# A change to a kernel

A Trainium2 kernel in Tile for eight cores. Each change is traced through the code before it is run; then its result is given, and at the end why.

## The inputs

From the reference program:

~~~python
kernel_name = 'mk_adaln_d1_jaxref_r4_de4731'
~~~

The reference program's inputs, by name, type and shape, before any split over the cores:

~~~text
L0_attn_x: bfloat16 [4, 1024, 512]
L0_attn_qn_g: bfloat16 [512]
L0_attn_qn_b: bfloat16 [512]
L0_attn_kvn_g: bfloat16 [512]
L0_attn_kvn_b: bfloat16 [512]
L0_attn_Wq: bfloat16 [512, 512]
L0_attn_bq: bfloat16 [512]
L0_attn_Wkv: bfloat16 [512, 1024]
L0_attn_bkv: bfloat16 [1024]
L0_attn_Wo: bfloat16 [512, 512]
L0_attn_bo: bfloat16 [512]
L0_attn_ln_g: bfloat16 [32]
L0_attn_ln_b: bfloat16 [32]
L0_ffn_w_gate: bfloat16 [2048, 512]
L0_ffn_w_up: bfloat16 [2048, 512]
L0_ffn_w_down: bfloat16 [512, 2048]
L0_c: bfloat16 [4, 512]
L0_wmod: bfloat16 [512, 3072]
~~~

## The kernel

This version passes the check below.

~~~python
from contextlib import ExitStack
import numpy as np
import ml_dtypes
import concourse.bass as bass
from concourse import mybir
from concourse.libnrt import (
    TRN2_NUM_CORES_PER_NODE,
    PhysicalAddress,
    get_dma_mask_from_physical,
    logical_to_physical_core_id,
)
from concourse.kernels.custom_comms.operand import DstId, remote_transfer
BF = mybir.dt.bfloat16
F32 = mybir.dt.float32
I32 = mybir.dt.int32
ALU = mybir.AluOpType
AF = mybir.ActivationFunctionType
ET = mybir.EngineType
ALL = [list(range(8))]
NODE = TRN2_NUM_CORES_PER_NODE
SHIFT = 36.0
GOOD = 8 * 8192 - 0.5
SCALE = 32.0 ** -0.5
def input_shard_spec():
    b = ("core_a", "core_b")
    e = ("core_a", "core_b", "hbm")
    return {
        "L0_attn_x": (b, None, None),
        "L0_ffn_w_gate": (e, None),
        "L0_ffn_w_up": (e, None),
        "L0_ffn_w_down": (None, e),
    }
def _tables():
    bf = ml_dtypes.bfloat16
    f = np.float32
    ident = np.eye(128, dtype=f)
    blk = np.kron(np.eye(4, dtype=f), np.ones((32, 32), f))
    cen = ident - blk / 32.0
    rot = np.zeros((128, 128), f)
    for i in range(64):
        rot[2 * i, 2 * i + 1] = -1.0
        rot[2 * i + 1, 2 * i] = 1.0
    cr = cen @ rot
    sel = np.kron(np.eye(4, dtype=f), np.ones((32, 1), f))
    selb = np.zeros((128, 512), f)
    for h in range(64):
        selb[h, 32 * (h % 16):32 * (h % 16) + 32] = 1.0
    consts = np.concatenate([ident, cen.T, cr.T, sel, selb], axis=1).astype(bf)
    freq = (np.arange(0, 32, 2, dtype=f) / f(32)) * np.log(f(30000.0)).astype(f)
    trig, mask = [], []
    for p in range(2):
        pos = (2 * np.arange(512) + p).astype(f)
        ang = (pos[:, None] * freq[None, :]).astype(f).astype(np.float64)
        ang = np.tile(np.repeat(ang, 2, axis=1), (1, 4)).T
        k = np.arange(128)[:, None]
        q = np.arange(128)[None, :]
        own = (k <= q).astype(f)
        oth = (k <= q).astype(f) if p == 1 else (k < q).astype(f)
        trig.append(np.concatenate([np.cos(ang), np.sin(ang)], axis=1))
        mask.append(np.concatenate([own, oth], axis=1))
    core = np.zeros((8, 4, 132), f)
    for r in range(8):
        core[r, r // 2, 0:128] = 1.0
        core[r, :, 128] = 0.25 if r in (0, 1, 6, 7) else 0.0
        core[r, :, 129] = 1.0 if r in (4, 5) else 0.0
    return consts, np.concatenate(trig, axis=0).astype(f), np.concatenate(mask, axis=0).astype(bf), core.reshape(32, 132)
def _phys(arm, rank):
    me = arm.logical
    return logical_to_physical_core_id(me - me % 8 + rank, arm.node_id_4, trn_type="TRN2")
def _send(cc, arm, rank, sem, src, dst):
    pd = _phys(arm, rank)
    mask = get_dma_mask_from_physical(arm.pa.phys, pd)
    pa = PhysicalAddress.from_phys(pd)
    cc.remote_dma_fused([remote_transfer(
        dst_ids=[DstId(rid=pa.rid, pnc=pa.pnc)], dma_engine_mask=mask,
        remote_sem=sem.sem, src=src, dst=dst)])
def _nmask(arm, src_rank, dst_rank):
    return bin(get_dma_mask_from_physical(_phys(arm, src_rank), _phys(arm, dst_rank))).count("1")
def kernel(tc, ins, outs):
    nc = tc.nc
    I = {k[3:]: v[:] for k, v in ins.items()}
    PE, V, S, G, SY = nc.tensor, nc.vector, nc.scalar, nc.gpsimd, nc.sync
    consts_np, trig_np, mask_np, core_np = _tables()
    d_const = nc.inline_tensor(consts_np, name="tab_const")
    d_trig = nc.inline_tensor(trig_np, name="tab_trig")
    d_mask = nc.inline_tensor(mask_np, name="tab_mask")
    d_core = nc.inline_tensor(core_np, name="tab_core")
    pid = nc.sync.partition_id()
    par = pid % 2
    PSUM = bass.MemoryType.PSUM
    with ExitStack() as es:
        pool = es.enter_context(tc.sbuf_pool(name="sb", bufs=1))
        wk = es.enter_context(tc.sbuf_pool(name="wk", bufs=2))
        psa = es.enter_context(tc.tile_pool(name="psa", bufs=3, space=PSUM))
        psv = es.enter_context(tc.tile_pool(name="psv", bufs=1, space=PSUM))
        pss = es.enter_context(tc.tile_pool(name="pss", bufs=2, space=PSUM))
        def sb(name, shape, dt=BF):
            return pool.tile(shape, dt, name=name)
        def pA(shape=(128, 512), dt=F32):
            return psa.tile(list(shape), dt, name="pa", tag="pa")
        def pS(shape=(128, 2, 512), dt=F32):
            return pss.tile(list(shape), dt, name="ps", tag="ps")
        x_sb = sb("x_sb", [128, 4, 512])
        rows = sb("rows", [40, 128])
        cst = sb("cst", [128, 900])
        trig = sb("trig", [128, 2, 512], F32)
        mtab = sb("mtab", [128, 2, 128])
        wm = sb("wm", [128, 4, 1024])
        wms = sb("wms", [128, 4, 256])
        core = sb("core", [4, 132], F32)
        wq = sb("wq", [128, 4, 512])
        wkk = sb("wkk", [128, 4, 512])
        wv = sb("wv", [128, 4, 512])
        wo = sb("wo", [128, 4, 512])
        wgu = sb("wgu", [128, 2, 2, 512])
        wg, wu = wgu[:, 0], wgu[:, 1]
        wd = sb("wd", [128, 4, 256])
        brow = sb("brow", [1, 1024])
        mine = sb("mine", [128, 3072])
        ev = [sb(f"ev{i}", [128, 8, 1024]) for i in range(3)]
        KV = 4 * 256 + 2 * 528
        kv = [sb(f"kv{f}", [128, KV]) for f in range(2)]
        kvr = [sb(f"kvr{f}", [128, KV]) for f in range(2)]
        fl_s = sb("fl_s", [1, 16], F32)
        fl_r = sb("fl_r", [1, 8, 16], F32)
        mm_s = sb("mm_s", [4, 2, 256])
        mm_r = sb("mm_r", [4, 8, 2, 256])
        ys = nc.dram_tensor("ys_gather", [4, 4, 128, 2, 512], BF, kind="Internal")
        ys2 = nc.dram_tensor("ys_again", [4, 4, 128, 2, 512], BF, kind="Internal")
        cc = es.enter_context(tc.collective(
            replica_groups=ALL, shared_outs=[*[e[:] for e in ev], *[k[:] for k in kvr], mm_r[:], fl_r[:], ys[:], ys2[:]], sems=12))
        with tc.manual_schedule(engines={ET.PE, ET.Activation, ET.DVE, ET.SP}):
            def v4(ap):
                return ap.rearrange("(k p) -> k p", p=128)
            G.dma_start(out=rows[0:16, :], in_=I["c"].rearrange("b (k p) -> (b k) p", p=128))
            SY.dma_start(out=cst[:], in_=d_const[:, :])
            wmv = I["wmod"].rearrange("(k p) n -> p k n", p=128)
            SY.dma_start(out=wm[:, :, 512:1024], in_=wmv[:, :, 512:1024])
            SY.dma_start(out=core[:], in_=d_core[bass.ds(pid * 4, 4), :])
            SY.dma_start(out=x_sb[:], in_=I["attn_x"][0].rearrange("(j p two) d -> p j (two d)", j=4, two=2)[:, :, bass.ds(par * 512, 512)])
            SY.dma_start(out=wm[:, :, 0:512], in_=wmv[:, :, 0:512])
            wkvv = I["attn_Wkv"].rearrange("(k p) n -> p k n", p=128)
            for i, n in enumerate(["attn_qn_g", "attn_qn_b", "attn_kvn_g", "attn_kvn_b", "attn_bq"]):
                G.dma_start(out=rows[16 + 4 * i:20 + 4 * i, :], in_=v4(I[n]))
            G.dma_start(out=rows[36:40, :], in_=v4(I["attn_bkv"][0:512]))
            lnrow = sb("lnrow", [2, 128])
            for i, n in enumerate(["attn_ln_g", "attn_ln_b"]):
                G.dma_start(out=lnrow[i:i + 1, :].rearrange("o (a d) -> o a d", a=4), in_=I[n].unsqueeze(0).unsqueeze(0).to_broadcast([1, 4, 32]))
            SY.dma_start(out=wg, in_=I["ffn_w_gate"].rearrange("(h p) d -> p h d", p=128))
            SY.dma_start(out=wu, in_=I["ffn_w_up"].rearrange("(h p) d -> p h d", p=128))
            SY.dma_start(out=wkk[:], in_=wkvv[:, :, 0:512])
            SY.dma_start(out=wd[:], in_=I["ffn_w_down"].rearrange("(k p) n -> p k n", p=128))
            SY.dma_start(out=wq[:], in_=I["attn_Wq"].rearrange("(k p) n -> p k n", p=128))
            SY.dma_start(out=trig[:], in_=d_trig[bass.ds(par * 128, 128), :].rearrange("p (c t) -> p c t", c=2))
            SY.dma_start(out=wv[:], in_=wkvv[:, :, 512:1024])
            SY.dma_start(out=wms[:], in_=wmv[:, :, bass.ds(pid * 256 + 1024, 256)])
            SY.dma_start(out=mtab[:], in_=d_mask[bass.ds(par * 128, 128), :].rearrange("p (c t) -> p c t", c=2))
            G.dma_start(out=brow[:, 0:512], in_=I["attn_bkv"][512:1024].unsqueeze(0))
            G.dma_start(out=brow[:, 512:1024], in_=I["attn_bo"].unsqueeze(0))
            SY.dma_start(out=wo[:], in_=I["attn_Wo"].rearrange("(k p) n -> p k n", p=128))
            ident = cst[:, 0:128]
            cenT = cst[:, 128:256]
            crT = cst[:, 256:384]
            sel = cst[:, 384:388]
            selb = cst[0:64, 388:900]
            ones_r = sb("ones_r", [1, 128])
            V.memset(ones_r[:], 1.0)
            for f in range(2):
                V.memset(kv[f][:, 1024:KV].rearrange("p (j h e) -> p j h e", j=2, h=16)[:, :, :, 32:33], 1.0)
            st1 = sb("st1", [128, 4, 2], F32)
            st2 = sb("st2", [128, 4, 2], F32)
            h_sb = sb("h_sb", [128, 4, 512])
            hnT = sb("hnT", [128, 4, 512])
            ca1 = sb("ca1", [128, 512])
            sa = sb("sa", [128, 512])
            c16 = sb("c16", [128, 16], F32)
            s_hi = sb("s_hi", [128, 4, 4])
            s_lo = sb("s_lo", [128, 4, 4])
            sbb = sb("sbb", [128, 4, 128])
            onehot = sb("onehot", [4, 128])
            nshift = sb("nshift", [128, 1], F32)
            V.memset(nshift[:], -SHIFT)
            ones_c = sb("ones_c", [128, 1], F32)
            V.memset(ones_c[:], 1.0)
            ones_cb = sb("ones_cb", [128, 1])
            V.memset(ones_cb[:], 1.0)
            V.memset(fl_s[:], 0.0)
            def stats(j, src, st):
                bs = wk.tile([128, 6], F32, name="bs")
                V.bn_stats(out=bs[:], in_=src[:, j, :])
                V.bn_aggr(out=st[:, j, :], in_=bs[:])
            def rsq_steps(v, y, t, it=2):
                V.tensor_scalar(out=t[:].bitcast(I32), in0=v.bitcast(I32), scalar1=1, scalar2=None, op0=ALU.logical_shift_right)
                yield
                V.tensor_scalar(out=y[:].bitcast(I32), in0=t[:].bitcast(I32), scalar1=-1.0, scalar2=float(0x5F3759DF), op0=ALU.mult, op1=ALU.add)
                yield
                for _ in range(it):
                    V.tensor_tensor(out=t[:], in0=y[:], in1=y[:], op=ALU.mult)
                    yield
                    V.scalar_tensor_tensor(out=t[:], in0=t[:], scalar=-0.5, in1=v, op0=ALU.mult, op1=ALU.mult)
                    yield
                    V.scalar_tensor_tensor(out=y[:], in0=t[:], scalar=1.5, in1=y[:], op0=ALU.add, op1=ALU.mult)
                    yield
            def run(*gens):
                gens = list(gens)
                while gens:
                    for g in list(gens):
                        try:
                            next(g)
                        except StopIteration:
                            gens.remove(g)
            def chain(*gens):
                for g in gens:
                    yield from g
            def rstd4(st, nm):
                v = wk.tile([128, 4], F32, name="rsv")
                y, t = sb("rs_y" + nm, [128, 4], F32), sb("rs_t" + nm, [128, 4], F32)
                V.tensor_scalar(out=v[:], in0=st[:, :, 1], scalar1=1e-5, scalar2=0.0, op0=ALU.add, op1=ALU.add)
                return y, rsq_steps(v[:], y, t)
            pc = pA((128, 16), BF)
            PE.transpose(pc[:], rows[0:16, :], ident[0:16, 0:16])
            pob = pA((128, 4), F32)
            ohc = sb("ohc", [128, 4], F32)
            V.tensor_copy(out=c16[:], in_=pc[:])
            th = sb("th", [128, 16], F32)
            S.activation(out=th[:], in_=c16[:], func=AF.Tanh, scale=0.5)
            V.tensor_copy(out=onehot[:], in_=core[:, 0:128])
            PE.matmul(pob[:], lhsT=onehot[:], rhs=ident[0:4, 0:4], start=True, stop=True)
            sl = sb("sl", [128, 16], F32)
            sown = sb("sown", [128, 4, 4], F32)
            sown1 = sb("sown1", [128, 4], F32)
            shv = s_hi[:].rearrange("p k b -> p b k")
            V.scalar_tensor_tensor(out=sl[:], in0=th[:], scalar=1.0, in1=c16[:], op0=ALU.add, op1=ALU.mult)
            V.tensor_copy(out=ohc[:], in_=pob[:])
            V.tensor_scalar(out=shv, in0=sl[:].rearrange("p (b k) -> p b k", b=4), scalar1=0.5, scalar2=0.0, op0=ALU.mult, op1=ALU.add)
            stats(0, x_sb, st1)
            V.tensor_tensor(out=sown[:], in0=s_hi[:], in1=ohc[:].unsqueeze(1).to_broadcast([128, 4, 4]), op=ALU.mult)
            V.reduce_sum(out=sown1[:], in_=sown[:], axis=mybir.AxisListType.X)
            V.tensor_copy(out=sbb[:], in_=sown1[:].unsqueeze(2).to_broadcast([128, 4, 128]))
            for j in range(1, 4):
                stats(j, x_sb, st1)
            r1, g1 = rstd4(st1, "a")
            run(g1)
            V.scalar_tensor_tensor(out=s_lo[:].rearrange("p k b -> p b k"), in0=sl[:].rearrange("p (b k) -> p b k", b=4), scalar=0.5, in1=shv, op0=ALU.mult, op1=ALU.subtract)
            for m, dst in ((1, ca1), (0, sa)):
                p = pA()
                for k in range(4):
                    PE.matmul(p[:], lhsT=sbb[:, k, :], rhs=wm[:, k, 512 * m:512 * m + 512], start=k == 0, stop=k == 3)
                if m == 1:
                    S.add(out=dst[:], in_=p[:], add=1.0)
                else:
                    S.copy(out=dst[:], in_=p[:])
            for j in (3, 0, 1, 2):
                V.tensor_scalar(out=h_sb[:, j], in0=x_sb[:, j], scalar1=st1[:, j, 0:1], scalar2=r1[:, j:j + 1], op0=ALU.subtract, op1=ALU.mult)
            G.tensor_tensor(out=h_sb[:, 3], in0=h_sb[:, 3], in1=ca1[:], op=ALU.mult)
            G.tensor_tensor(out=h_sb[:, 3], in0=h_sb[:, 3], in1=sa[:], op=ALU.add)
            colt = sb("colt", [128, 26], F32)
            pc = pA((128, 48), BF)
            PE.transpose(pc[:, 0:40], rows[0:40, :], ident[0:40, 0:40])
            PE.transpose(pc[:, 40:42], lnrow[:], ident[0:2, 0:2])
            V.tensor_copy(out=colt[:], in_=pc[:, 16:42])
            qg, qb, kg, kb = (colt[:, 4 * i:4 * i + 4] for i in range(4))
            lng, lnb = colt[:, 24:25], colt[:, 25:26]
            qkb = sb("qkb", [128, 2, 4])
            V.tensor_copy(out=qkb[:, 0], in_=qb)
            V.tensor_copy(out=qkb[:, 1], in_=kb)
            for h in range(2):
                pt = pA((128, 1024), BF)
                for n, w in enumerate((wg, wu)):
                    for k in range(4):
                        PE.transpose(pt[:, n * 512 + k * 128:n * 512 + k * 128 + 128], w[:, h, 128 * k:128 * k + 128], ident)
                S.copy(out=mine[:, 1024 * h:1024 * h + 1024], in_=pt[:])
            for j in range(4):
                if j < 3:
                    V.tensor_tensor(out=h_sb[:, j], in0=h_sb[:, j], in1=ca1[:], op=ALU.mult)
                    V.tensor_tensor(out=h_sb[:, j], in0=h_sb[:, j], in1=sa[:], op=ALU.add)
                stats(j, h_sb, st2)
            waits = []
            pt = pA((128, 1024), BF)
            for h in range(2):
                for k in range(4):
                    PE.transpose(pt[:, h * 512 + k * 128:h * 512 + k * 128 + 128], wd[:, k, 128 * h:128 * h + 128], ident)
            S.mul(out=mine[:, 2048:3072], in_=pt[:], mul=0.5)
            for i in range(3):
                n = cc.remote_dma_broadcast_einops(ev[i][:], mine[:, 1024 * i:1024 * i + 1024], remote_sem=cc.sems[7 + i], repeat="R p f -> S p R f")
                waits.append((cc.sems[7 + i], n, ev[i][:]))
            pb = pA((128, 8), F32)
            bqk = sb("bqk", [128, 8], F32)
            for g in range(4):
                for k in range(4):
                    PE.matmul(pb[:, 4 + g:5 + g], lhsT=wkk[:, k, 128 * g:128 * g + 128], rhs=qkb[:, 1, k:k + 1], start=k == 0, stop=k == 3)
            for k in range(4):
                G.tensor_scalar(out=wkk[:, k], in0=wkk[:, k], scalar1=kg[:, k:k + 1], scalar2=0.0, op0=ALU.mult, op1=ALU.add)
            for g in range(4):
                for k in range(4):
                    PE.matmul(pb[:, g:g + 1], lhsT=wq[:, k, 128 * g:128 * g + 128], rhs=qkb[:, 0, k:k + 1], start=k == 0, stop=k == 3)
            for k in range(4):
                G.tensor_scalar(out=wq[:, k], in0=wq[:, k], scalar1=qg[:, k:k + 1], scalar2=0.0, op0=ALU.mult, op1=ALU.add)
            bv2 = sb("bv2", [1, 512])
            def v_prep():
                pv = pA((1, 512), F32)
                for k in range(4):
                    PE.matmul(pv[:], lhsT=qkb[:, 1, k:k + 1], rhs=wv[:, k, :], start=k == 0, stop=False)
                PE.matmul(pv[:], lhsT=ones_r[:, 0:1], rhs=brow[:, 0:512], start=False, stop=True)
                S.copy(out=bv2[:], in_=pv[:])
                for k in range(4):
                    G.tensor_scalar(out=wv[:, k], in0=wv[:, k], scalar1=kg[:, k:k + 1], scalar2=0.0, op0=ALU.mult, op1=ALU.add)
            v_prep()
            if True:
                pm = pA((4, 256), F32)
                for i in range(8):
                    PE.matmul(pm[:], lhsT=(s_hi if i < 4 else s_lo)[:, i % 4, :], rhs=wms[:, i % 4, :], start=i == 0, stop=i == 7)
                m0 = wk.tile([4, 256], F32, name="xh")
                m1 = wk.tile([4, 256], F32, name="xh")
                m2 = wk.tile([4, 256], F32, name="m2", bufs=1)
                S.copy(out=m0[:], in_=pm[:])
            r2, g2_ = rstd4(st2, "b")
            run(g2_)
            for j in range(4):
                hn = wk.tile([128, 512], BF, name="hn")
                V.tensor_scalar(out=hn[:], in0=h_sb[:, j], scalar1=st2[:, j, 0:1], scalar2=r2[:, j:j + 1], op0=ALU.subtract, op1=ALU.mult)
                pt = pA((128, 4, 128), BF)
                for k in range(4):
                    PE.transpose(pt[:, k, :], hn[:, 128 * k:128 * k + 128], ident)
                S.copy(out=hnT[:, :, 128 * j:128 * j + 128], in_=pt[:])
            V.tensor_tensor(out=bqk[:], in0=pb[:], in1=colt[:, 16:24], op=ALU.add)
            ep = sb("ep", [128, 4], F32)
            V.tensor_tensor(out=ep[:], in0=st2[:, :, 0], in1=st2[:, :, 0], op=ALU.mult)
            V.tensor_tensor(out=ep[:], in0=ep[:], in1=st2[:, :, 1], op=ALU.add)
            V.tensor_scalar(out=ep[:], in0=ep[:], scalar1=1e-20, scalar2=512.0 * SCALE / 1e-5, op0=ALU.max, op1=ALU.mult)
            V.reciprocal(out=ep[:], in_=ep[:])
            def mod_dve():
                V.tensor_scalar(out=m1[:], in0=m0[:], scalar1=0.0, scalar2=2.0, op0=ALU.is_ge, op1=ALU.mult)
                V.scalar_tensor_tensor(out=m2[:], in0=m0[:], scalar=-1.0, in1=m0[:], op0=ALU.mult, op1=ALU.max)
                V.tensor_scalar(out=m2[:], in0=m2[:], scalar1=core[:, 128:129], scalar2=0.0, op0=ALU.max, op1=ALU.add)
                V.tensor_scalar(out=m1[:], in0=m1[:], scalar1=-1.0, scalar2=0.0, op0=ALU.add, op1=ALU.add)
                V.tensor_tensor(out=m0[:], in0=m1[:], in1=m2[:], op=ALU.mult)
                V.tensor_scalar(out=m0[:], in0=m0[:], scalar1=core[:, 129:130], scalar2=0.0, op0=ALU.add, op1=ALU.add)
                V.tensor_copy(out=mm_s[:, 0], in_=m0[:])
                V.tensor_tensor(out=mm_s[:, 1], in0=m0[:], in1=mm_s[:, 0], op=ALU.subtract)
                n0 = cc.remote_dma_broadcast_einops(mm_r[:].rearrange("p r c n -> p r (c n)"), mm_s[:].rearrange("p c n -> p (c n)"), remote_sem=cc.sems[0], repeat="R p f -> S p R f")
                waits.append((cc.sems[0], n0, mm_r[:]))
                yield
            run(mod_dve())
            qT = sb("qT", [128, 4, 512])
            kTv = [kv[f][:, 0:1024].rearrange("p (g t) -> p g t", g=4) for f in range(2)]
            vAv = [kv[f][:, 1024:KV].rearrange("p (j h e) -> p j h e", j=2, h=16) for f in range(2)]
            kTr = [kvr[f][:, 0:1024].rearrange("p (g t) -> p g t", g=4) for f in range(2)]
            vAr = [kvr[f][:, 1024:KV].rearrange("p (j h e) -> p j h e", j=2, h=16) for f in range(2)]
            Q = {}
            def proj(w, f):
                wt, off = (wkk, 4) if w == "k" else (wq, 0)
                t0 = 256 * f
                t1 = wk.tile([128, 4, 256], BF, name="t1")
                t2 = wk.tile([128, 4, 256], BF, name="t2")
                tr = [trig[:, c, t0:t0 + 256].unsqueeze(1).to_broadcast([128, 2, 256]) for c in range(2)]
                for gp in range(2):
                    pa = pA((128, 2, 256))
                    A = wk.tile([128, 2, 256], F32, name="Aqk", bufs=3)
                    for g in (2 * gp, 2 * gp + 1):
                        for k in range(4):
                            PE.matmul(pa[:, g % 2], lhsT=wt[:, k, 128 * g:128 * g + 128], rhs=hnT[:, k, t0:t0 + 256], start=k == 0, stop=k == 3)
                    for g in (2 * gp, 2 * gp + 1):
                        S.activation(out=A[:, g % 2], in_=pa[:, g % 2], func=AF.Identity, bias=bqk[:, off + g:off + g + 1])
                    G.tensor_tensor(out=t2[:, 2 * gp:2 * gp + 2], in0=A[:], in1=tr[1], op=ALU.mult)
                    V.tensor_tensor(out=t1[:, 2 * gp:2 * gp + 2], in0=A[:], in1=tr[0], op=ALU.mult)
                Q[w, f] = (t1, t2)
                yield
            def rot(w, f):
                t1, t2 = Q[w, f]
                pr = pS((128, 4, 256))
                if f == 0:
                    rc = wk.tile([128, 4, 256], F32, name="rc" + w, bufs=1)
                elif w == "k":
                    rc = wgu[:].rearrange("p a b d -> p (a b d)").bitcast(F32).rearrange("p (g t) -> p g t", g=4)
                else:
                    rc = wkk[:].rearrange("p a d -> p (a d)").bitcast(F32).rearrange("p (g t) -> p g t", g=4)
                sq = wk.tile([128, 4, 256], BF, name="sq" + w, bufs=1)
                for gp in range(2):
                    PE.matmul(pr[:, 2 * gp:2 * gp + 2], lhsT=cenT, rhs=t1[:, 2 * gp:2 * gp + 2], start=True, stop=False)
                    PE.matmul(pr[:, 2 * gp:2 * gp + 2], lhsT=crT, rhs=t2[:, 2 * gp:2 * gp + 2], start=False, stop=True)
                S.activation(out=sq[:], in_=pr[:], func=AF.Square)
                S.copy(out=rc[:], in_=pr[:])
                Q[w, f] = (rc, sq)
                yield
            def var(f):
                pq = pA((128, 2, 2, 16))
                vv = wk.tile([128, 2, 2, 16], F32, name="vv", bufs=1)
                for i, w in enumerate("kq"):
                    rc, sq = Q[w, f]
                    for j in range(2):
                        for g in range(4):
                            PE.matmul(pq[:, j, i, 4 * g:4 * g + 4], lhsT=sq[:, g, 128 * j:128 * j + 128], rhs=sel, start=True, stop=True)
                V.scalar_tensor_tensor(out=vv[:].rearrange("p j w h -> p j (w h)"), in0=pq[:].rearrange("p j w h -> p j (w h)"), scalar=1.0 / 32.0,
                                       in1=ep[:, 2 * f:2 * f + 2].unsqueeze(2).to_broadcast([128, 2, 32]), op0=ALU.mult, op1=ALU.add)
                y = wk.tile([128, 2, 2, 16], F32, name="rs_yqk", bufs=1)
                t = wk.tile([128, 2, 2, 16], F32, name="rs_tqk", bufs=1)
                yield from (rsq_steps(vv[:].rearrange("p j w h -> p (j w h)"), y[:].rearrange("p j w h -> p (j w h)"), t[:].rearrange("p j w h -> p (j w h)")))
                rr = wk.tile([128, 2, 2, 2, 16], BF, name="rr", bufs=1)
                V.tensor_copy(out=rr[:, :, :, 0, :], in_=y[:])
                V.tensor_tensor(out=rr[:, :, :, 1, :], in0=y[:], in1=rr[:, :, :, 0, :], op=ALU.subtract)
                Q["rr", f] = rr
                yield
            def bct(f):
                rr = Q["rr", f]
                prr = pA((64, 2, 128), BF)
                for j in range(2):
                    PE.transpose(prr[:, j, :], rr[:, j].rearrange("p w c h -> p (w c h)"), ident)
                rrT = wk.tile([64, 256], BF, name="rrT", bufs=1)
                V.tensor_copy(out=rrT[:], in_=prr[:].rearrange("h j t -> h (j t)"))
                Q["rrT", f] = rrT
                yield
            def scale(w, f):
                rrT, rc = Q["rrT", f], Q[w, f][0]
                o = 0 if w == "k" else 32
                t0 = 256 * f
                for gp in range(2):
                    pg = pA((128, 2, 256))
                    for g2 in range(2):
                        g = 2 * gp + g2
                        PE.matmul(pg[:, g2], lhsT=selb[o:o + 32, 128 * g:128 * g + 128], rhs=rrT[o:o + 32, :], start=True, stop=True, tile_position=(o, 0))
                    if w == "k":
                        V.scalar_tensor_tensor(out=kTv[f][:, 2 * gp:2 * gp + 2, :], in0=pg[:], scalar=lng, in1=rc[:, 2 * gp:2 * gp + 2], op0=ALU.mult, op1=ALU.mult)
                    else:
                        q_ = wk.tile([128, 2, 256], F32, name="Aqk", bufs=3)
                        V.scalar_tensor_tensor(out=q_[:], in0=pg[:], scalar=lng, in1=rc[:, 2 * gp:2 * gp + 2], op0=ALU.mult, op1=ALU.mult)
                        V.tensor_scalar(out=qT[:, 2 * gp:2 * gp + 2, t0:t0 + 256], in0=q_[:], scalar1=lnb, scalar2=0.0, op0=ALU.add, op1=ALU.add)
                    yield
            def v_gen(f):
                for j in range(2):
                    pa = pA()
                    for k in range(4):
                        PE.matmul(pa[:], lhsT=hnT[:, k, 256 * f + 128 * j:256 * f + 128 * j + 128], rhs=wv[:, k, :], start=k == 0, stop=False)
                    PE.matmul(pa[:], lhsT=ones_r[:], rhs=bv2[:], start=False, stop=True)
                    S.copy(out=vAv[f][:, j, :, 0:32], in_=pa[:].rearrange("p (h e) -> p h e", h=16))
                    yield
            def exchange(f):
                for arm in tc.SwitchCoreId([ET.Pool], n=NODE):
                    r = arm.logical % 8
                    _send(cc, arm, r ^ 1, cc.sems[1 + f], kv[f][:], kvr[f][:])
                    cc.wait_inc(cc.sems[1 + f], _nmask(arm, r ^ 1, r), acquire=[kvr[f][:]])
                yield
            ga = sb("ga", [128, 512], F32)
            gb = sb("gb", [128, 512], F32)
            cbsb = sb("cbsb", [128, 8], F32)
            x2 = sb("x2", [128, 4, 512], F32)
            def mod_rest():
                for s0, dst in ((0, ga), (6, gb)):
                    p = pA()
                    for c in range(2):
                        PE.matmul(p[:], lhsT=onehot[:], rhs=mm_r[:, s0:s0 + 2, c, :], start=c == 0, stop=c == 1)
                    S.copy(out=dst[:], in_=p[:])
                    yield
                pc = pA((128, 8))
                for i in range(8):
                    s0 = (4 if i < 4 else 2) + (i % 4) // 2
                    for c in range(2):
                        PE.matmul(pc[:, i:i + 1], lhsT=mm_r[:, s0, c, 128 * (i % 2):128 * (i % 2) + 128], rhs=onehot[:, 0:1], start=c == 0, stop=c == 1)
                V.tensor_copy(out=cbsb[:], in_=pc[:])
                yield
            lall = sb("lall", [128, 4, 2, 8], F32)
            h2T = h_sb
            def normalise(po, hh, atok, l):
                ao = wk.tile([128, 8, 33], F32, name="ao")
                V.tensor_copy(out=ao[:], in_=po[:])
                V.reciprocal(out=l, in_=ao[:, :, 32])
                V.tensor_tensor(out=atok[:, :, 2 * hh:2 * hh + 2, :].rearrange("p g r e -> p r g e"),
                                in0=ao[:, :, 0:32].rearrange("p (r g) e -> p r g e", r=2),
                                in1=l.rearrange("p (r g) -> p r g", r=2).unsqueeze(3).to_broadcast([128, 2, 4, 32]), op=ALU.mult)
            def out_proj(jq, atok):
                pt = pA((128, 4, 128), BF)
                for g in range(4):
                    PE.transpose(pt[:, g, :], atok[:, g].rearrange("p r e -> p (r e)"), ident)
                aT = wk.tile([128, 4, 128], BF, name="aT")
                V.tensor_copy(out=aT[:], in_=pt[:])
                yield
                yield
                pa = pA()
                for g in range(4):
                    PE.matmul(pa[:], lhsT=aT[:, g, :], rhs=wo[:, g, :], start=g == 0, stop=False)
                PE.matmul(pa[:], lhsT=ones_r[:], rhs=brow[:, 512:1024], start=False, stop=True)
                tf = wk.tile([128, 512], F32, name="Aqk", bufs=3)
                V.tensor_tensor(out=tf[:], in0=pa[:], in1=ga[:], op=ALU.mult)
                V.tensor_tensor(out=x2[:, jq], in0=tf[:], in1=x_sb[:, jq], op=ALU.add)
                yield jq
            def attn(jqs):
                units = [(jq, hh) for jq in jqs for hh in range(2)]
                state = {}
                todo = []
                def av(job):
                    jq, hh, n, n_kb, s, j, pt = job
                    if n == 0:
                        state["po"] = psv.tile([128, 8, 33], F32, name="po", tag="pv")
                    po = state["po"]
                    vt = (vAv, vAr)[s][j // 2]
                    for rr in range(2):
                        for g in range(4):
                            PE.matmul(po[:, rr * 4 + g, :], lhsT=pt[:, rr, g, :], rhs=vt[:, j % 2, 4 * g + 2 * hh + rr, :],
                                      start=n == 0 and rr == 0 and g == 0, stop=n == n_kb - 1 and rr == 1 and g == 3, skip_group_check=True)
                    if n == n_kb - 1:
                        if hh == 0:
                            state["atok"] = wk.tile([128, 4, 4, 32], BF, name="hn")
                        normalise(po, hh, state["atok"], lall[:, jq, hh, :])
                        if hh == 1:
                            state["out"] = out_proj(jq, state["atok"])
                masks = []
                def mask(pt, s):
                    pv_ = pt[:].rearrange("p r g q -> p (r g) q")
                    V.tensor_tensor(out=pv_, in0=pv_, in1=mtab[:, s, :].unsqueeze(1).to_broadcast([128, 8, 128]), op=ALU.mult)
                def out_step():
                    if "out" in state:
                        try:
                            return next(state["out"])
                        except StopIteration:
                            del state["out"]
                for jq, hh in units:
                    kbs = [(s, j) for j in range(jq, -1, -1) for s in (0, 1)]
                    for n, (s, j) in enumerate(kbs):
                        kt = (kTv, kTr)[s][j // 2]
                        ps = pS()
                        for g in range(4):
                            for rr in range(2):
                                r = 2 * hh + rr
                                PE.matmul(ps[:, rr, 128 * g:128 * g + 128], lhsT=kt[32 * r:32 * r + 32, g, 128 * (j % 2):128 * (j % 2) + 128],
                                          rhs=qT[32 * r:32 * r + 32, g, 128 * jq:128 * jq + 128], start=True, stop=True, tile_position=(32 * r, 0))
                        pt = wk.tile([128, 2, 4, 128], BF, name="pt", bufs=6)
                        S.activation(out=pt[:].rearrange("p r g q -> p r (g q)"), in_=ps[:], func=AF.Exp, scale=SCALE, bias=nshift[:])
                        if j == jq:
                            masks.append((pt, s))
                        todo.append((jq, hh, n, len(kbs), s, j, pt))
                        done = out_step()
                        if len(todo) > (3 if jq else 1):
                            av(todo.pop(0))
                        while len(masks) > (1 if jq and j == jq else 0):
                            mask(*masks.pop(0))
                        yield done
                while masks:
                    mask(*masks.pop(0))
                while todo:
                    done = out_step()
                    av(todo.pop(0))
                    yield done
                while "out" in state:
                    yield out_step()
            def ln2(j):
                st = wk.tile([128, 2], F32, name="st3")
                bs = wk.tile([128, 6], F32, name="bs")
                V.bn_stats(out=bs[:], in_=x2[:, j])
                V.bn_aggr(out=st[:], in_=bs[:])
                yield
                v = wk.tile([128, 1], F32, name="rsv2")
                r, t = wk.tile([128, 1], F32, name="rs_y2"), wk.tile([128, 1], F32, name="rs_t2")
                V.tensor_scalar(out=v[:], in0=st[:, 1:2], scalar1=1e-5, scalar2=0.0, op0=ALU.add, op1=ALU.add)
                for i, _ in enumerate(rsq_steps(v[:], r, t)):
                    if i % 4 == 3:
                        yield
                xh = wk.tile([128, 512], BF, name="xh")
                V.tensor_scalar(out=xh[:], in0=x2[:, j], scalar1=st[:, 0:1], scalar2=r[:], op0=ALU.subtract, op1=ALU.mult)
                for _ in range((1, 2, 2, 8)[j]):
                    yield
                pt = pA((128, 4, 128), BF)
                for g in range(4):
                    PE.transpose(pt[:, g, :], xh[:, 128 * g:128 * g + 128], ident)
                for g in range(4):
                    V.tensor_scalar(out=h2T[:, g, 128 * j:128 * j + 128], in0=pt[:, g, :], scalar1=cbsb[:, g:g + 1], scalar2=cbsb[:, 4 + g:5 + g], op0=ALU.mult, op1=ALU.add)
                yield
            ov = outs[0][:].rearrange("b (j t) d -> j b (t d)", j=4)
            oi = outs[0][0].rearrange("(j p two) d -> j two p d", j=4, two=2)
            def store(jt, y):
                SY.dma_start(out=oi[jt, 0], in_=hnT[:, jt])
                SY.dma_start(out=oi[jt, 1], in_=y[jt, 0, :, 1, :])
                SY.dma_start(out=ov[jt, 1:4], in_=y[jt, 1:4].rearrange("b p two d -> b (p two d)"))
            def some(g, n):
                for _ in range(n):
                    try:
                        next(g)
                    except StopIteration:
                        return
                    yield
            def send_y(jt, sem):
                for arm in tc.SwitchCoreId([ET.Pool, ET.SP], n=NODE):
                    r = arm.logical % 8
                    if r:
                        _send(cc, arm, 0, cc.sems[sem], hnT[:, jt], ys[jt, r // 2, :, r % 2, :])
                    else:
                        cc.wait_inc(cc.sems[sem], sum(_nmask(arm, q, 0) for q in range(1, 8)), acquire=[ys[jt]])
                        store(jt, ys)
            gTv = wm[:].rearrange("p k (a t) -> p (k a) t", t=256)
            wide = {"on": False, "n": 0}
            def ffn(jt, send=True):
                gT = gTv[:, :, 128 * (jt % 2):128 * (jt % 2) + 128]
                pend = []
                def gate():
                    for u, tt, pp in pend:
                        V.scalar_tensor_tensor(out=tt[:], in0=tt[:], scalar=1.0, in1=pp[:, 0, :], op0=ALU.add, op1=ALU.mult)
                        V.tensor_tensor(out=gT[:, u:u + 2, :], in0=tt[:].rearrange("p (h t) -> p h t", h=2), in1=pp[:, 1, :].rearrange("p (h t) -> p h t", h=2), op=ALU.mult)
                    pend.clear()
                for u in range(0, 16, 2):
                    wide["n"] += 1
                    if wide["on"] and wide["n"] % 3:
                        pp = pS((128, 2, 256))
                    else:
                        pp = pA((128, 2, 256))
                    for q in range(2):
                        for i in range(2):
                            h, R = (u + i) // 8, (u + i) % 8
                            for k in range(4):
                                c0 = 512 * q + 128 * k
                                PE.matmul(pp[:, q, 128 * i:128 * i + 128], lhsT=ev[h][:, R, c0:c0 + 128], rhs=h2T[:, k, 128 * jt:128 * jt + 128], start=k == 0, stop=k == 3)
                        if not q:
                            gate()
                            yield 0.55, 0.13
                    tt = wk.tile([128, 256], BF, name="tt", bufs=3)
                    S.activation(out=tt[:], in_=pp[:, 0, :], func=AF.Tanh, scale=0.5)
                    pend.append((u, tt, pp))
                    yield 0.55, 0.13
                gate()
                pa = pA()
                for i in range(16):
                    h, R = i // 8, i % 8
                    PE.matmul(pa[:], lhsT=gT[:, i, :], rhs=ev[2][:, R, 512 * h:512 * h + 512], start=i == 0, stop=i == 15)
                    if i % 2 == 1 and i < 15:
                        yield 0.55, 0.0
                tf = wk.tile([128, 512], F32, name="Aqk", bufs=3)
                V.tensor_tensor(out=tf[:], in0=pa[:], in1=gb[:], op=ALU.mult)
                V.tensor_tensor(out=hnT[:, jt], in0=tf[:], in1=x2[:, jt], op=ALU.add)
                if send:
                    send_y(jt, 3 + jt)
                yield 0.55, 0.0
            run(chain(proj("k", 0), proj("q", 0), rot("k", 0), proj("k", 1), rot("q", 0), proj("q", 1)))
            for sem, n, ap in reversed(waits):
                cc.wait_inc(sem, n, acquire=[ap])
            run(var(0), chain(rot("k", 1), v_gen(0)))
            run(chain(rot("q", 1), bct(0), scale("k", 0)))
            run(exchange(0))
            run(var(1), scale("q", 0))
            att = attn((0, 1, 2, 3))
            fill = chain(v_gen(1), bct(1), scale("k", 1), exchange(1), mod_rest(), scale("q", 1))
            norms, ready = [], []
            t_pe = t_act = 0.0
            steps = 0
            live = True
            last = None
            def step(q):
                try:
                    return next(q[0])
                except StopIteration:
                    q.pop(0)
                    return None
            while live or norms or len(ready) > 1 or (ready and last is None):
                if live and (t_act <= t_pe + 0.9 or not ready):
                    try:
                        done = next(att)
                        t_pe = max(t_pe, t_act - 1.0) + 0.5
                        t_act = max(t_act, t_pe) + 1.0
                    except StopIteration:
                        live, done = False, None
                        okm = wk.tile([128, 64], BF, name="okm", bufs=1)
                        lf = lall[:].rearrange("p j h r -> p (j h r)")
                        V.tensor_scalar(out=okm[:], in0=lf, scalar1=1e-34, scalar2=1.0, op0=ALU.is_ge, op1=ALU.mult)
                        V.scalar_tensor_tensor(out=okm[:], in0=lf, scalar=1e30, in1=okm[:], op0=ALU.is_le, op1=ALU.mult)
                        wide["on"] = True
                    steps += 1
                    for _ in range(1):
                        if fill is not None and next(fill, "end") == "end":
                            fill = None
                    if done is not None:
                        norms.append((done, ln2(done)))
                    tick = True
                else:
                    tick = not live
                    if ready:
                        c = step(ready)
                        if c:
                            t_pe, t_act = t_pe + c[0], t_act + c[1]
                if tick and norms:
                    jt, g = norms[0]
                    if next(g, "end") == "end":
                        norms.pop(0)
                        ready.append(ffn(jt))
                        if jt == 3:
                            last = 3
            ffb = chain(*ready)
            run(some(ffb, 4))
            pf = psv.tile([1, 64], F32, name="pf", tag="pv")
            PE.matmul(pf[:], lhsT=ones_cb[:], rhs=okm[:], start=True, stop=True)
            V.reduce_sum(out=fl_s[:, 0:1], in_=pf[:], axis=mybir.AxisListType.X)
            nf = cc.remote_dma_broadcast_einops(fl_r[:], fl_s[:], remote_sem=cc.sems[10], repeat="R p f -> S p R f")
            cc.wait_inc(cc.sems[10], nf, acquire=[fl_r[:]])
            run(some(ffb, 8))
            ftot = wk.tile([1, 1], F32, name="ftot", bufs=1)
            fbad = wk.tile([1, 1], I32, name="fbad", bufs=1)
            V.reduce_sum(out=ftot[:], in_=fl_r[:, :, 0], axis=mybir.AxisListType.X)
            V.tensor_scalar(out=fbad[:], in0=ftot[:], scalar1=GOOD, scalar2=1.0, op0=ALU.is_lt, op1=ALU.mult)
            run(ffb)
            bad = nc.values_load(fbad[0:1, 0:1], min_val=0, max_val=1)
            with tc.If(bad != 0):
                mT = wk.tile([128, 2, 128], F32, name="Aqk", bufs=3)
                mneg = wk.tile([128, 2, 128], F32, name="Aqk", bufs=3)
                pm = pA((128, 2, 128), BF)
                for c in range(2):
                    PE.transpose(pm[:, c, :], mtab[:, c, :], ident)
                V.tensor_copy(out=mT[:], in_=pm[:])
                V.tensor_scalar(out=mneg[:], in0=mT[:], scalar1=1e30, scalar2=-1e30, op0=ALU.mult, op1=ALU.add)
                for jq in range(4):
                    kbs = [(c, j) for j in range(jq + 1) for c in (0, 1)]
                    w = 128 * len(kbs)
                    atok = wk.tile([128, 4, 4, 32], BF, name="hn")
                    for hh in range(2):
                        po = psv.tile([128, 8, 33], F32, name="po", tag="pv")
                        for i in range(8):
                            rr, g = i // 4, i % 4
                            r = 2 * hh + rr
                            ps = pS((128, 1024))
                            for n, (c, j) in enumerate(kbs):
                                kt = (kTv, kTr)[c][j // 2]
                                PE.matmul(ps[:, 128 * n:128 * n + 128], lhsT=qT[32 * r:32 * r + 32, g, 128 * jq:128 * jq + 128],
                                          rhs=kt[32 * r:32 * r + 32, g, 128 * (j % 2):128 * (j % 2) + 128], start=True, stop=True, tile_position=(32 * r, 0))
                            ss = wk.tile([128, 1024], F32, name="rck", bufs=1)
                            V.tensor_copy(out=ss[:, 0:w], in_=ps[:, 0:w])
                            dg = ss[:, w - 256:w].rearrange("p (c t) -> p c t", c=2)
                            V.tensor_tensor(out=dg, in0=dg, in1=mT[:], op=ALU.mult)
                            V.tensor_tensor(out=dg, in0=dg, in1=mneg[:], op=ALU.add)
                            mx = wk.tile([128, 1], F32, name="mx")
                            V.reduce_max(out=mx[:], in_=ss[:, 0:w], axis=mybir.AxisListType.X)
                            V.tensor_scalar(out=mx[:], in0=mx[:], scalar1=-SCALE, scalar2=0.0, op0=ALU.mult, op1=ALU.add)
                            pp = wk.tile([128, 1024], BF, name="pt", bufs=6)
                            S.activation(out=pp[:, 0:w], in_=ss[:, 0:w], func=AF.Exp, scale=SCALE, bias=mx[:])
                            pt_ = pA((128, 8, 128), BF)
                            for n in range(len(kbs)):
                                PE.transpose(pt_[:, n, :], pp[:, 128 * n:128 * n + 128], ident)
                            pT = wk.tile([128, 8, 128], BF, name="pt", bufs=6)
                            V.tensor_copy(out=pT[:, 0:len(kbs)], in_=pt_[:, 0:len(kbs)])
                            for n, (c, j) in enumerate(kbs):
                                PE.matmul(po[:, i, :], lhsT=pT[:, n, :], rhs=(vAv, vAr)[c][j // 2][:, j % 2, 4 * g + r, :],
                                          start=i == 0 and n == 0, stop=i == 7 and n == len(kbs) - 1, skip_group_check=True)
                        normalise(po, hh, atok, lall[:, jq, hh, :])
                    run(out_proj(jq, atok))
                for jt in range(4):
                    run(ln2(jt))
                    run(ffn(jt, send=False))
                for arm in tc.SwitchCoreId([ET.Pool, ET.SP], n=NODE):
                    r = arm.logical % 8
                    if r:
                        for jt in range(4):
                            _send(cc, arm, 0, cc.sems[11], hnT[:, jt], ys2[jt, r // 2, :, r % 2, :])
                    else:
                        cc.wait_inc(cc.sems[11], 4 * sum(_nmask(arm, q, 0) for q in range(1, 8)), acquire=[ys2[:]])
                        for jt in range(4):
                            store(jt, ys2)
~~~

## The check

Each version is built for the chip and then run in the instruction-level simulator with its race detector on. The run must end, and the outputs must be finite and agree with the reference within bounds. A version can fail by a data race, a semaphore race, a deadlock, NaN or inf, wrong values, a read of memory that it has not written, or a refusal by the build. The simulator fills memory that was never written with NaN and refuses most reads of bytes that still belong to an earlier tile. Tile gives a tile its slot at its first write; tiles of one tag take their slots in the order in which the code first writes them, while other ready work may be reordered; a deadlock over slots is found when the kernel is built. The race detector takes semaphore waits and drains, with what follows from them, as order. Queue order serves between TensorE's matmuls and transposes, except in the row-tile case below; on another engine it does not order a compute instruction's write after an earlier compute instruction's read, whatever the distance. It also counts as data races, when nothing orders them, two engines on one PSUM bank and 32-partition quadrant, reads included; two matmuls from different row tiles of one tiling mode into one bank and quadrant; and two Pool instructions in which different Q7 cores both read or both write the same 16 partitions, the cores being counted from each operand's start partition. A wait on an engine's compute instruction covers its earlier compute instructions. Most reads of SBUF or PSUM bytes last written under another tensor's name are refused, padding included.

## Change 1, to the kernel above

~~~diff
--- before.py
+++ after.py
@@ -419,6 +419,7 @@
                     for g2 in range(2):
                         g = 2 * gp + g2
                         PE.matmul(pg[:, g2], lhsT=selb[o:o + 32, 128 * g:128 * g + 128], rhs=rrT[o:o + 32, :], start=True, stop=True, tile_position=(o, 0))
+                    yield
                     if w == "k":
                         V.scalar_tensor_tensor(out=kTv[f][:, 2 * gp:2 * gp + 2, :], in0=pg[:], scalar=lng, in1=rc[:, 2 * gp:2 * gp + 2], op0=ALU.mult, op1=ALU.mult)
                     else:
@@ -479,6 +480,7 @@
                 for g in range(4):
                     PE.matmul(pa[:], lhsT=aT[:, g, :], rhs=wo[:, g, :], start=g == 0, stop=False)
                 PE.matmul(pa[:], lhsT=ones_r[:], rhs=brow[:, 512:1024], start=False, stop=True)
+                yield
                 tf = wk.tile([128, 512], F32, name="Aqk", bufs=3)
                 V.tensor_tensor(out=tf[:], in0=pa[:], in1=ga[:], op=ALU.mult)
                 V.tensor_tensor(out=x2[:, jq], in0=tf[:], in1=x_sb[:, jq], op=ALU.add)
@@ -661,7 +663,7 @@
                         V.scalar_tensor_tensor(out=okm[:], in0=lf, scalar=1e30, in1=okm[:], op0=ALU.is_le, op1=ALU.mult)
                         wide["on"] = True
                     steps += 1
-                    for _ in range(1):
+                    for _ in range(1 + steps % 2):
                         if fill is not None and next(fill, "end") == "end":
                             fill = None
                     if done is not None:
~~~

### Trace

1. Hunks in order.
 - `scale`: a `yield` between the `pg` matmuls (tag "pa", psa, bufs=3) and the DVE read of `pg`. Each call now yields four times, and `pg` stays live over a yield.
 - `out_proj`: a `yield` between the `pa` matmuls and the `tf`/`x2` operations. A second "pa" tile stays live over a yield, and `x2[:, jq]` comes one step later.
 - Main loop: `fill` advances `1 + steps % 2` times per attention step, so two on odd steps and one on even.

2. Is each fill product still traced before attention reads it? The new calls are: `v_gen(1)` 1–2, `bct(1)` 3, `scale("k",1)` 4–7, `exchange(1)` 8, `mod_rest` 9 (`ga`), 10 (`gb`), 11 (`cbsb`), `scale("q",1)` 12–15. `steps += 1` precedes the loop, so cumulative calls after steps 1 to 10 are 2, 3, 5, 6, 8, 9, 11, 12, 14, 15. Thus `kTv[1]` ends at step 5, `exchange(1)` is traced at step 5, `ga` at 6, `cbsb` at 7 and the upper half of `qT` at 10. Before the change these fell at 5, 6, 7, 9 and 11.

3. First readers. `units` gives jq=0 steps 1–4, jq=1 steps 5–12, jq=2 from 13. `j // 2 == 1` and `qT` columns 256 and up first occur at step 13, after step 10. `exchange(1)` sends `kv[1]` at call 8, after calls 1, 2, 5 and 7 wrote it; the 1.0 columns were set by the early memset. Call 8 runs the rest of `scale` (nothing after its last yield) before the send, so no half-written `kTv[1]` leaves.

4. The readers of `ga` and `cbsb`. With `len(todo) > 3`, the last jq=0 job leaves at step 7 and sets `state["out"]`. `out_step` then runs at 8 (transposes, `aT`), 9 (empty), 10 (`pa` matmuls, new yield), 11 (`tf`, `x2`, `yield jq`), 12 (end, deleted). `ga` exists from step 6. `ln2(0)` starts at step 11, after `cbsb` at 7.

5. Does the longer `out_proj` get overwritten in `state["out"]`, or its `done` lost? jq=1 ends at step 12 and its last job leaves at 15; `x2` follows at 19 and deletion at 20. jq=2 leaves at 27 and finishes at 31. For jq=3, steps 41–43 empty `todo`, then `while "out" in state` runs 44 to 48, with `done` = 3 at 47. The new yield hands back None, which `if done is not None` drops. All four `ln2` generators start after their `x2` row is traced.

6. Can three "pa" slots run out? Across yields, `ffn` holds one tile: `pp`, or `pa` in its second part. Inside a step it reaches two, until `gate()` reads the old one. `out_proj` now holds one, at the step it stops on its new yield. `scale` holds one only between calls 4 and 15. `ln2`, `bct`, `mod_rest` and the `pt` of `out_proj` read theirs before yielding.
 - Steps 4–10 (fill): no `ffn` exists, since `ln2(0)` starts at 11. At most `pg` plus `out_proj` plus one transient: three. Step 8 stops with `pg` of call 12 held; step 10 opens `pa`, and call 15 reads its `pg` opened at call 14 in step 9.
 - Later: `pa` of `out_proj`, old `pp`, new `pp`: three. Or `pa`, `pp`, the `pt` of `ln2`: three.
 No fourth first write precedes the reader of the first, so trace order is itself a workable schedule; only ready[0] is stepped, which closes the case of two `ffn` at once.

7. After attention, `wide["on"]` puts some `pp` in pss (bufs=2). Attention's `ps` tiles are all consumed by then, and at most two `pp` live.

8. Startup runs. `run(var(1), scale("q", 0))` now interleaves over more turns. `pq` is read in the first turn of `var`, so pq and one `pg` fit. `rr` is rewritten only at the end of `var(1)`, and `bct(0)` has already read it. `rrT` (bufs=1) is rewritten by `bct(1)`, traced after this run, hence after `scale("q",0)`.

9. Banks and row tiles: `pg` is 2×256×4 = 2048 bytes, one bank, written from row tile `o` only, with `start=True, stop=True`, so the longer pause leaves no open accumulation. Attention's `ps` sits in pss banks. A slot's next writer comes after the reader of the old tile, which itself follows the matmuls. "Aqk" tiles `q_` and `tf` are both created after the new yields, so their hold times do not grow.

10. Aliases: `rc` for f=1 lives in `wgu` and `wkk`; nothing writes them during the fill. `hnT` is rewritten by `ffn` only after `v_gen(1)`, calls 1–2. Semaphore counts are untouched, and every core traces the same order.

11. Forecast: the version should pass. The riskiest new access is the late DVE read of `pa` in `out_proj` beside the `pp` pairs of `ffn`; it is closed by `gate()` running in the same step as the new `pp`, which keeps the peak at three slots.

Verdict before the run: it passes the check (chance of passing: 92 in 100).

### Result

The version passed the check.

## Why change 1 passed

A near version read memory that it had not written, or went out of bounds:

~~~text
concourse.bass_interp.WorkerFailure: Worker process crashed during simulation: 1 (exit code 1), 2 (exit code 1), 3 (exit code 1), 4 (exit code 1), 5 (exit code 1), 6 (exit code 1), 7 (exit code 1), 8 (exit code 1)
Worker 1 raised RuntimeError: Attempt to read data for sbuf tensor qT_438 (id: 80) accessed memory that's uninitialized
(The other workers' errors are in this exception's `raised`, and on stderr.)
~~~

From that version to this one:

~~~diff
--- before.py
+++ after.py
@@ -664,5 +664,5 @@
                         wide["on"] = True
                     steps += 1
-                    for _ in range(1):
+                    for _ in range(1 + steps % 2):
                         if fill is not None and next(fill, "end") == "end":
                             fill = None
~~~

The delicate place is the order in which `fill` and attention are traced. The first hunk makes every `scale` call yield four times instead of two, so `fill` needs 15 calls before `scale("q", 1)` has written all of `qT` for tokens 256 and up; call 13 writes the first group pair and call 15 the second. Attention first reads those columns with jq=2, at step 13 (jq=0 takes steps 1–4, jq=1 steps 5–12). In the main loop `done = next(att)` comes before the fill calls of the same step.

With `for _ in range(1):`, call 13 comes after step 13's matmuls have been traced, so they read `qT` columns that nothing traced so far has written. That is the near version's message, "qT_438 ... uninitialized". The message names the tensor but not the reading instruction; the code leaves only these matmuls. The lower columns are written by `run(var(1), scale("q", 0))` before `att` exists, and the only other reader of `qT`, the block under `tc.If(bad != 0)`, is traced after `fill` has ended.

`for _ in range(1 + steps % 2):` makes two calls on odd steps and one on even. The running totals are 2, 3, 5, 6, 8, 9, 11, 12, 14, 15, so the last `qT` write is traced at step 10, three steps before its first reader.

The rule is Tile's: dependencies are recorded as each instruction is traced, so a read can depend only on a write traced before it. The check refuses most reads of unwritten memory, as it did the near version's read of `qT`.

On a chip. No chip run of this version is shown, and a pass in the simulator leaves that open.

The trace in hindsight. Steps 2 and 3 decided it: 15 calls end at step 10 and the first reader of the upper `qT` columns is at step 13; both recount correctly. Step 4's chain also holds: `state["out"]` is set at step 7 and `x2` row 0 is traced at step 11, after `ga` at 6 and `cbsb` at 7. The trace compared the new schedule only with the unchanged kernel; it did not work out that the yields in `scale` without the second fill call would put call 13 behind its reader, which is what the near run shows. The result settles, for the build and the simulator, the slot question of step 6. No step rested on left-out lines.

To carry over. When yields are added to a generator that is advanced a fixed number of times per step, recount the step at which its last write is traced against the step of the first reader, minding which of the two runs first within a step.
